# A change to a kernel

A Trainium2 kernel in raw Bass. Each change is traced through the code before it is run; then its result is given, and at the end why.

## The inputs

From the reference program:

~~~python
kernel_name = 'mk_seq_preln_d1_jaxref_r2_7df2fe'
_drawn_inputs = setup_inputs
def setup_inputs(seed: int=0):
    np.random.seed(seed)
    _w = jnp.asarray
    def _L0_attn_setup():
        import jax, jax.numpy as jnp
        import numpy as np
        from jax import lax
        N_EMBD = 512
        N_HEAD = 16
        HEAD_DIM = N_EMBD // N_HEAD
        EPS = 1e-06
        B, T = (4, 1024)
        def _feature_map(x):
            return jax.nn.elu(x) + 1.0
        key = jax.random.key(seed)
        ks = jax.random.split(key, 5)
        scale = 1.0 / np.sqrt(N_EMBD)
        return {'x': jax.random.normal(ks[0], (B, T, N_EMBD), jnp.float32), 'W_attn': jax.random.normal(ks[1], (N_EMBD, 3 * N_EMBD), jnp.float32) * scale, 'b_attn': jax.random.normal(ks[2], (3 * N_EMBD,), jnp.float32) * 0.01, 'W_proj': jax.random.normal(ks[3], (N_EMBD, N_EMBD), jnp.float32) * scale, 'b_proj': jax.random.normal(ks[4], (N_EMBD,), jnp.float32) * 0.01}
    _L0_attn_in = _L0_attn_setup()
    def _L0_ffn_setup():
        import jax, jax.numpy as jnp
        import numpy as np
        FP8_MAX = 448.0
        SCALE = 1.0
        _FP8_DTYPE = getattr(jnp, 'float8_e4m3fn', jnp.float16)
        def quantize_e4m3(t, scale):
            return jnp.clip(t / scale, -FP8_MAX, FP8_MAX).astype(_FP8_DTYPE)
        key = jax.random.key(seed)
        kx, kw = jax.random.split(key)
        B, N, C, F = (8, 2048, 512, 512)
        x = jax.random.normal(kx, (B, N, C), dtype=jnp.float32)
        weight = jax.random.normal(kw, (F, C), dtype=jnp.float32) * 0.02
        bias = jnp.zeros((F,), dtype=jnp.float32)
        return {'x': x, 'weight': weight, 'bias': bias}
    _L0_ffn_in = _L0_ffn_setup()
    _d = {'L0_attn_x': _L0_attn_in['x'], 'L0_attn_W_attn': _L0_attn_in['W_attn'], 'L0_attn_b_attn': _L0_attn_in['b_attn'], 'L0_attn_W_proj': _L0_attn_in['W_proj'], 'L0_attn_b_proj': _L0_attn_in['b_proj'], 'L0_ffn_weight': _L0_ffn_in['weight'], 'L0_ffn_bias': _L0_ffn_in['bias']}
    _x0 = _d['L0_attn_x']
    _d['L0_attn_x'] = jax.random.normal(jax.random.fold_in(jax.random.key(seed), 1), (8, 1024, 512), dtype=_x0.dtype)
    del _x0
    return _d
def setup_inputs(seed=0):
    import zlib
    import numpy as np
    out = dict(_drawn_inputs(seed))
    spreads = {'L0_ffn_bias': (0.0, 0.1)}
    factors = {'L0_attn_b_attn': 4.521, 'L0_attn_b_proj': 4.684}
    for name, (base, spread) in spreads.items():
        noise = np.random.default_rng([zlib.crc32(name.encode()), seed]).standard_normal(out[name].shape)
        drawn = base * np.exp(spread * noise) if base else spread * noise
        out[name] = jnp.asarray(drawn.astype(out[name].dtype))
    for name, factor in factors.items():
        out[name] = (out[name] * factor).astype(out[name].dtype)
    return out
~~~

## The kernel

This version passes the check below.

~~~python
from contextlib import ExitStack
import concourse.bass as bass
from concourse import mybir
ALU = mybir.AluOpType
ACT = mybir.ActivationFunctionType
AX = mybir.AxisListType
F32 = mybir.dt.float32
F32R = mybir.dt.float32r
F16 = mybir.dt.float16
BF16 = mybir.dt.bfloat16
F8 = mybir.dt.float8e4
I32 = mybir.dt.int32
D = 512
B = 8
T = 1024
P = 128
NT = B * T // P
NB = NT // 4
PER = T // P
LN_EPS = 1e-5
DEN_EPS = 1e-6
NX = 14
NR = 3
MASK_DVE = 1
DIRECT = 3
class Queues:
    ENGINES = ("pe", "act", "dve", "pool", "sp")
    def __init__(self):
        self.ops = {e: [] for e in self.ENGINES}
        self.count = {e: 0 for e in self.ENGINES}
    def do(self, eng, fn, *waits, tick=True):
        self.ops[eng].append((waits, fn, tick and (eng, 1)))
        if tick:
            self.count[eng] += 1
            return eng, self.count[eng]
        return None
    def dma(self, eng, fn, name, value, *waits):
        self.ops[eng].append((waits, fn, (name, 16)))
        return name, value
    def run(self, eng, e, sems):
        seen = {}
        for waits, fn, tick in self.ops[eng]:
            for name, value in waits:
                if seen.get(name, 0) < value:
                    e.wait_ge(sems[name], value)
                    seen[name] = value
            ins = fn(e)
            if tick:
                ins.then_inc(sems[tick[0]], tick[1])
def build(nc, x_d, wa_d, ba_d, wp_d, bp_d, wf_d, bf_d, out_d):
    ctx = ExitStack()
    with ctx:
        def sb(name, shape, dt):
            return ctx.enter_context(nc.sbuf_tensor(name, shape, dt))
        def psum(name):
            return ctx.enter_context(nc.psum_tensor(name, [P, 512], F32))
        xs = sb("xs", [P, NX, D], F32)
        xn = sb("xn", [P, 2, D], F32)
        xnhl = sb("xnhl", [P, 4, 2, D], F16)
        xt = sb("xt", [P, 8, D], F16)
        qkv = [sb(f"qkv{i}", [P, 12, D], F32) for i in range(2)]
        ktok = sb("ktok", [P, 2, D], F32)
        rel = sb("rel", [P, 2, D], F32)
        sm = sb("sm", [P, 4, D], F32)
        state = sb("state", [P, 2, D], F32)
        delta = sb("delta", [P, D], F32)
        cum = sb("cum", [P, 2, D], F32)
        carry = sb("carry", [P, 4], F32)
        qch = sb("qch", [P, D], F32R)
        qcl = sb("qcl", [P, D], F32R)
        rden = [sb(f"rden{i}", [P, 4, D], F32) for i in range(2)]
        y = sb("y", [P, D], F32)
        yh = sb("yh", [P, 2, D], F16)
        yl = sb("yl", [P, 2, D], F16)
        x2 = sb("x2", [P, 2, D], F32)
        x28 = sb("x28", [P, D], F8)
        x2b = sb("x2b", [P, 2, D], BF16)
        x2t = sb("x2t", [P, 2, 4, P], BF16)
        o16 = sb("o16", [P, 2, D], F16)
        wh = sb("wh", [P, 4, 3 * D], F16)
        wl = sb("wl", [P, 4, 3 * D], F16)
        wph = sb("wph", [P, 4, D], F16)
        wpl = sb("wpl", [P, 4, D], F16)
        wft = sb("wft", [P, 4, D], BF16)
        causal = sb("causal", [P, P], BF16)
        blk = sb("blk", [P, P], F32)
        blkr = sb("blkr", [P, P], F32R)
        ident = sb("ident", [P, P], F32)
        bqk = sb("bqk", [P, 8], F32)
        bv = sb("bv", [P, D], F32)
        bp = sb("bp", [P, D], F32)
        bf = sb("bf", [P, D], F32)
        half = sb("half", [P, 1], F32)
        st1 = sb("st1", [P, 4, 12], F32)
        st2 = sb("st2", [P, 4, 12], F32)
        wm = sb("wm", [P, 26], F32)
        R = [psum(f"R{i}") for i in range(NR)]
        S = [psum(f"S{i}") for i in range(4)]
        Y = psum("Y")
        xth, xtl = xt[:, 0:4, :], xt[:, 4:8, :]
        UP_W, UP_P = wm[:, 5:6], wm[:, 12:13]
        UN_W, UN_V, UN_P = wm[:, 4:5], wm[:, 19:20], wm[:, 24:25]
        q = Queues()
        do = q.do
        dma_sems = ["wa0", "wa1", "wa2", "wa3", "wp", "wf", "bias", "xt0", "xt1", "xt2", "xt3", "x2t0", "x2t1"] + [f"xi{i}" for i in range(NX)] + [f"xo{i}" for i in range(NX)]
        sems = {n: ctx.enter_context(nc.semaphore(f"s_{n}")) for n in [*Queues.ENGINES, *dma_sems]}
        tok = {}
        ring = {"n": 0, "free": [()] * NR}
        def take():
            r = ring["n"] % NR
            ring["n"] += 1
            return r, ring["free"][r]
        def give(r, *tokens):
            ring["free"][r] = tokens
        def group(r, frees, mms, *waits):
            last = None
            for i, (o, a, b, start, stop) in enumerate(mms):
                last = do("pe", lambda e, o=o, a=a, b=b, s=start, t=stop: e.matmul(
                    o, a, b, start=s, stop=t, skip_group_check=True),
                    *(waits if i == 0 else ()), *(frees if i == 0 else ()), tick=i == len(mms) - 1)
            return last
        def transposes(r, frees, ins, *waits):
            last = None
            for i, a in enumerate(ins):
                last = do("pe", lambda e, a=a, i=i: e.transpose(R[r][:, i * P:(i + 1) * P], a, ident[:, :]),
                          *(waits if i == 0 else ()), *(frees if i == 0 else ()), tick=i == len(ins) - 1)
            return last
        def four(t):
            return t.rearrange("p (g m) -> p g m", g=4)
        def over(t):
            return t.unsqueeze(1).broadcast_to([P, 4, P])
        def load_x(m):
            i = m % NX
            waits = (tok["store", m - NX],) if m >= NX else (tok["wpl"],) if m >= NX - 4 else ()
            tok["load", m] = q.dma("sp", lambda e: e.dma_start(xs[:, i, :], x_d[m * P:(m + 1) * P, :]),
                                   f"xi{i}", 16 * (m // NX + 1), *waits)
        raw = qkv[1][:, :, :].rearrange("p a n -> p (a n)").rearrange("p (k n) -> p k n", k=4)
        raw_p = xs[:, NX - 4:NX, :]
        x32 = sm
        for m in range(4):
            load_x(m)
        for k in range(4):
            tok["wa", k] = q.dma("sp", lambda e, k=k: e.dma_start(raw[:, k, :], wa_d[k * P:(k + 1) * P, :]),
                                 f"wa{k}", 16)
        q.dma("act", lambda e: e.dma_start(bqk[:, :], ba_d[0:2 * D].rearrange("(i p) -> p i", p=P),
                                           allow_slow_non_contiguous=True), "bias", 16)
        q.dma("act", lambda e: e.dma_start(bp[:, :], bp_d.partition_broadcast(P)), "bias", 32)
        q.dma("act", lambda e: e.dma_start(bv[:, :], ba_d[2 * D:3 * D].partition_broadcast(P)), "bias", 48)
        tok["bias"] = q.dma("act", lambda e: e.dma_start(bf[:, :], bf_d.partition_broadcast(P)), "bias", 64)
        tok["wf"] = q.dma("sp", lambda e: e.dma_start(rden[1][:, :, :], wf_d.rearrange("(k p) n -> p k n", p=P)),
                          "wf", 16)
        for m in range(4, 10):
            load_x(m)
        tok["wp"] = q.dma("sp", lambda e: e.dma_start(raw_p, wp_d.rearrange("(k p) n -> p k n", p=P)),
                          "wp", 16)
        z = do("pool", lambda e: e.memset(ident[:, :], 0.0))
        tok["ident"] = do("pool", lambda e: e.affine_select(
            out=ident[:, :], in_=ident[:, :], compare_op=ALU.not_equal, fill=1.0, base=0,
            pattern=[[-1, P]], channel_multiplier=1), z)
        z = do("pool", lambda e: e.memset(causal[:, :], 1.0))
        tok["causal"] = do("pool", lambda e: e.affine_select(
            out=causal[:, :], in_=causal[:, :], compare_op=ALU.is_ge, fill=0.0, base=0,
            pattern=[[1, P]], channel_multiplier=-1), z)
        z = do("pool", lambda e: e.memset(blk[:, :], 0.0))
        for h in range(4):
            z = do("pool", lambda e, h=h: e.memset(blk[32 * h:32 * h + 32, 32 * h:32 * h + 32], 1.0), z)
        tok["blk"] = z
        tok["blkr"] = do("act", lambda e: e.activation(blkr[:, :], blk[:, :], ACT.Copy), z)
        tok["half"] = do("pool", lambda e: e.memset(half[:, :], -0.5), z)
        def norm(src, dst, st, key, n, ready, reuse):
            row = st[:, n % 4, :]
            free = (tok[key, n - 4],) if n >= 4 else ()
            a = do("dve", lambda e: e.bn_stats(row[:, 0:6], src), ready, *free)
            a = do("dve", lambda e: e.bn_aggr(row[:, 6:8], row[:, 0:6]), a)
            do("dve", lambda e: e.tensor_scalar(row[:, 8:9], row[:, 6:7], -1.0, None, ALU.mult), a, tick=False)
            a = do("dve", lambda e: e.tensor_scalar(row[:, 9:10], row[:, 7:8], LN_EPS, None, ALU.add))
            a = do("pool", lambda e: e.tensor_tensor(row[:, 10:11], row[:, 9:10], half[:, :], ALU.pow), a, tok["half"])
            tok[key, n] = do("pool", lambda e: e.tensor_scalar(
                dst, src, row[:, 8:9], row[:, 10:11], ALU.add, ALU.mult), a, *reuse)
        def ln1(m):
            i = m % NX
            reuse = () if m < 2 else (tok["t1", m - 2],) if m < 6 else (tok["xnl", m - 2],)
            norm(xs[:, i, :], xn[:, m % 2, :], st1, "xn", m, tok["load", m], reuse)
        def ln1_parts(m):
            hi, lo = xnhl[:, m % 4, 0, :], xnhl[:, m % 4, 1, :]
            reuse = (tok["xt", m - 4],) if m >= 8 else ()
            a = do("act", lambda e: e.activation(hi, xn[:, m % 2, :], ACT.Copy), tok["xn", m], *reuse)
            tok["xnl", m] = do("dve", lambda e: e.tensor_tensor(lo, xn[:, m % 2, :], hi, ALU.subtract), a, *reuse)
        def add_bp(m):
            i = m % NX
            tok["xb", m] = do("pool", lambda e: e.tensor_tensor(xs[:, i, :], xs[:, i, :], bp[:, :], ALU.add),
                              tok["xn", m], tok["bias"])
        def t1(m):
            j, t = divmod(m, 4)
            cols = slice(t * P, (t + 1) * P)
            if j:
                tok["xt", m] = q.dma("sp", lambda e: e.dma_start(
                    xt[:, :, cols], xnhl[:, t, :, :].rearrange("p a n -> p (a n)"), transpose=True),
                    f"xt{t}", 16 * j, tok["xnl", m], tok["qkv", j - 1, 8 + t])
                return
            r, free = take()
            tok["t1", m] = transposes(r, free, [xn[:, m % 2, k * P:(k + 1) * P] for k in range(4)],
                                      tok["xn", m], tok["ident"])
            tok["x32", m] = do("act", lambda e: e.activation(x32[:, :, cols], four(R[r][:, :]), ACT.Copy),
                               tok["t1", m])
            give(r, tok["x32", m])
        def t1_parts(m):
            cols = slice(m * P, (m + 1) * P)
            a = do("act", lambda e: e.activation(xth[:, :, cols], x32[:, :, cols], ACT.Copy), tok["x32", m])
            tok["xt", m] = do("dve", lambda e: e.tensor_tensor(xtl[:, :, cols], x32[:, :, cols], xth[:, :, cols],
                                                               ALU.subtract), a)
        def proj_qkv(j, i):
            dst = qkv[j % 2]
            r, free = take()
            mms = []
            last_use = (tok["av", 4 * j - 5],) if j >= 2 else ()
            if i < 8:
                cols = slice(i * P, (i + 1) * P)
                direct = j == 0 and i < DIRECT
                for k in range(4):
                    for a, b in ((raw, x32),) if direct else ((wh, xth), (wh, xtl), (wl, xth)):
                        mms.append((R[r][:, :], a[:, k, cols], b[:, k, :], not mms, False))
                mms[-1] = (*mms[-1][:4], True)
                if direct:
                    waits = [tok["x32", t] for t in range(4)] + [tok["wa", k] for k in range(4)]
                    un = 1.0
                else:
                    waits = [tok["xt", 4 * j + t] for t in range(4)] + [tok["w", i // 2], tok["up_w"]]
                    un = UN_W
                tok["qkv", j, i] = group(r, free, mms, *waits)
                reuse = last_use + ((tok["qc", j - 2, i % 4],) if j >= 2 else ())
                e1 = do("act", lambda e: e.activation(dst[:, i, :], R[r][:, :], ACT.Exp, scale=un,
                                                      bias=bqk[:, i:i + 1]),
                        tok["qkv", j, i], tok["bias"], *reuse)
                u = tok.get("nrel", 0)
                tok["nrel"] = u + 1
                a = do("act", lambda e: e.activation(rel[:, u % 2, :], R[r][:, :], ACT.Relu, scale=un,
                                                     bias=bqk[:, i:i + 1]),
                       *((tok["phi_n", u - 2],) if u >= 2 else ()))
                give(r, a)
                tok["phi", j, i] = tok["phi_n", u] = do("dve", lambda e: e.scalar_tensor_tensor(
                    dst[:, i, :], dst[:, i, :], 1.0, rel[:, u % 2, :], ALU.min, ALU.add), a)
            else:
                t = i - 8
                cols = slice(t * P, (t + 1) * P)
                for k in range(4):
                    for a, b in ((xth, wh), (xth, wl), (xtl, wh)):
                        mms.append((R[r][:, :], a[:, k, cols], b[:, k, 2 * D:], not mms, len(mms) == 11))
                tok["qkv", j, i] = group(r, free, mms, tok["xt", 4 * j + t], tok["w", 5])
                tok["v", j, t] = do("dve", lambda e: e.scalar_tensor_tensor(
                    dst[:, i, :], R[r][:, :], UN_V, bv[:, :], ALU.mult, ALU.add),
                    tok["qkv", j, i], tok["up_w"], tok["bv"], *last_use)
                give(r, tok["v", j, t])
        def denominators(j, g):
            src = qkv[j % 2]
            u = 4 * j + g
            c = cum[:, g % 2, :]
            start = 0.0 if j % 2 == 0 else carry[:, g:g + 1]
            reuse = (tok["qcl", u - 2],) if u >= 2 else ()
            a = do("dve", lambda e: e.tensor_tensor_scan(c, src[:, 4 + g, :], src[:, 4 + g, :], start,
                                                         ALU.add, ALU.bypass),
                   tok["phi", j, 4 + g], *reuse, *((tok["carry", j - 1, g],) if j % 2 else ()))
            if j % 2 == 0:
                a = tok["carry", j, g] = do("dve", lambda e: e.tensor_copy(carry[:, g:g + 1], c[:, D - 1:D]), a)
            tok["qc", j, g] = do("pool", lambda e: e.tensor_tensor(c, c, src[:, g, :], ALU.mult), a,
                                 tok["phi", j, g])
        def den_parts(j, g):
            u = 4 * j + g
            c = cum[:, g % 2, :]
            reuse = (tok["den", u - 1],) if u else ()
            a = do("act", lambda e: e.activation(qch[:, :], c, ACT.Copy), tok["qc", j, g], *reuse)
            tok["qcl", u] = do("dve", lambda e: e.tensor_tensor(qcl[:, :], c, qch[:, :].bitcast(F32), ALU.subtract),
                               a, *reuse)
        def den(j, g):
            u = 4 * j + g
            r, free = take()
            mms = [(R[r][:, :], blkr[:, :], qch[:, :], True, False), (R[r][:, :], blkr[:, :], qcl[:, :], False, True)]
            tok["den", u] = group(r, free, mms, tok["blkr"], tok["qcl", u])
            reuse = (tok["y", 4 * j - 5],) if j >= 2 else (tok["wft"],)
            tok["dene", j, g] = do("act", lambda e: e.activation(rden[j % 2][:, g, :], R[r][:, :], ACT.Copy,
                                                                 bias=DEN_EPS), tok["den", u], *reuse)
            give(r, tok["dene", j, g])
        def invert(j, g, c):
            cols = slice(c * P, (c + 1) * P)
            tok["rden", j, g, c] = do("dve", lambda e: e.reciprocal(rden[j % 2][:, g, cols], rden[j % 2][:, g, cols]),
                                      tok["dene", j, g])
        def parts(n):
            j, c = divmod(n, 4)
            return qkv[j % 2], j, c, slice(c * P, (c + 1) * P)
        def k_tokens(n):
            src, j, c, cols = parts(n)
            if n % PER == PER - 1:
                return
            r, free = take()
            a = transposes(r, free, [src[:, 4 + g, cols] for g in range(4)],
                           *(tok["phi", j, 4 + g] for g in range(4)))
            tok["ktok", n] = do("act", lambda e: e.activation(ktok[:, n % 2, :], R[r][:, :], ACT.Copy), a,
                                *((tok["delta", n - 2],) if ("delta", n - 2) in tok else ()))
            give(r, tok["ktok", n])
        def scores(n, groups):
            src, j, c, cols = parts(n)
            mm = {}
            for g in groups:
                for h in range(4):
                    rows = slice(32 * h, 32 * h + 32)
                    free = (tok["s_read", n - 1, h],) if n and g == 0 else ()
                    mm[h] = do("pe", lambda e, g=g, h=h, rows=rows: e.matmul(
                        S[h][:, g * P:(g + 1) * P], src[rows, 4 + g, cols], src[rows, g, cols],
                        start=True, stop=True),
                        tok["phi", j, g], tok["phi", j, 4 + g], *free, tick=g == 3)
            if 3 not in groups:
                return
            for h in range(4):
                reuse = (tok["av", n - 1],) if n else (tok["xt", 3], tok["qkv", 0, DIRECT - 1])
                if h < MASK_DVE:
                    tok["s_read", n, h] = tok["sm", n, h] = do("dve", lambda e, h=h: e.tensor_tensor(
                        four(sm[:, h, :]), four(S[h][:, :]), over(causal[:, :]), ALU.mult),
                        mm[h], tok["causal"], *reuse)
                else:
                    a = do("act", lambda e, h=h: e.activation(sm[:, h, :], S[h][:, :], ACT.Copy), mm[h], *reuse)
                    tok["s_read", n, h] = a
                    tok["sm", n, h] = do("pool", lambda e, h=h: e.affine_select(
                        out=four(sm[:, h, :]), in_=four(sm[:, h, :]), compare_op=ALU.is_ge, fill=0.0, base=0,
                        pattern=[[0, 4], [1, P]], channel_multiplier=-1), a)
        def update(n):
            src, j, c, cols = parts(n)
            if n % PER == PER - 1:
                return
            r, free = take()
            mms = [(R[r][:, g * P:(g + 1) * P], ktok[:, n % 2, g * P:(g + 1) * P],
                    src[:, 8 + c, g * P:(g + 1) * P], True, True) for g in range(4)]
            tok["delta", n] = group(r, free, mms, tok["ktok", n], tok["v", j, c])
            new = state[:, (n + 1) % 2, :]
            reuse = (tok["av", n - 1],) if n else ()
            if n % PER == 0:
                a = do("dve", lambda e: e.tensor_tensor(four(new), four(R[r][:, :]), over(blk[:, :]), ALU.mult),
                       tok["delta", n], tok["blk"], *reuse)
                tok["state", n + 1] = a
            else:
                a = do("dve", lambda e: e.tensor_tensor(four(delta[:, :]), four(R[r][:, :]), over(blk[:, :]),
                                                        ALU.mult),
                       tok["delta", n], *((tok["added"],) if "added" in tok else ()))
                tok["state", n + 1] = tok["added"] = do("pool", lambda e: e.tensor_tensor(
                    new, state[:, n % 2, :], delta[:, :], ALU.add), a, tok["state", n], *reuse)
            give(r, a)
        def values(n):
            src, j, c, cols = parts(n)
            first = n % PER == 0
            free = (tok["y", n - 1],) if n else ()
            if not first:
                for g in range(4):
                    do("pe", lambda e, g=g: e.matmul(
                        Y[:, g * P:(g + 1) * P], state[:, n % 2, g * P:(g + 1) * P], src[:, g, cols],
                        start=g == 0, stop=False, skip_group_check=True), tok["state", n], *free, tick=False)
            for g in range(4):
                for h in range(4):
                    col = (4 * g + h) * 32
                    a = do("pe", lambda e, g=g, h=h, col=col: e.matmul(
                        Y[32 * h:32 * h + 32, g * P:(g + 1) * P], src[:, 8 + c, col:col + 32],
                        sm[:, h, g * P:(g + 1) * P], start=first and g == 0, stop=True, skip_group_check=True),
                        tok["sm", n, h], tok["v", j, c], *free, tick=g == 3 and h == 3)
            tok["av", n] = a
            reuse = (tok["yl", n - 1], tok["yh", n - 1]) if n else ()
            tok["y", n] = do("dve", lambda e: e.tensor_tensor(four(y[:, :]), four(Y[:, :]),
                                                                  rden[j % 2][:, :, cols], ALU.mult),
                             a, *(tok["rden", j, g, c] for g in range(4)), *reuse)
            reuse = (tok["proj", n - 2],) if n >= 2 else ()
            tok["yh", n] = do("act", lambda e: e.activation(yh[:, n % 2, :], y[:, :], ACT.Copy), tok["y", n], *reuse)
            tok["yl", n] = do("pool", lambda e: e.tensor_tensor(
                yl[:, n % 2, :], y[:, :], yh[:, n % 2, :], ALU.subtract), tok["yh", n], *reuse)
        def proj(n):
            r, free = take()
            mms = []
            for g in range(4):
                for a, b in ((yh, wph), (yh, wpl), (yl, wph)):
                    mms.append((R[r][:, :], a[:, n % 2, g * P:(g + 1) * P], b[:, g, :], not mms, len(mms) == 11))
            tok["proj", n] = group(r, free, mms, tok["yl", n], tok["wpl"])
            x = xs[:, n % NX, :]
            a = do("dve", lambda e: e.scalar_tensor_tensor(x, R[r][:, :], UN_P, x, ALU.mult, ALU.add),
                   tok["proj", n], tok["xb", n])
            give(r, a)
            norm(x, x2[:, n % 2, :], st2, "x2", n, a, (tok["x28", n - 2] if n >= 2 else tok["wf_tmp"],))
            tok["x1b", n] = do("pool", lambda e: e.tensor_tensor(x, x, bf[:, :], ALU.add), tok["x2", n])
        def t2(n):
            i = n % 2
            if n >= NT - 2:
                r, free = take()
                a = transposes(r, free, [x2[:, i, k * P:(k + 1) * P] for k in range(4)], tok["x2", n])
                a = tok["x28", n] = do("act", lambda e: e.activation(x28[:, :], R[r][:, :], ACT.Copy, saturate=False),
                                       a, tok["x2b", n - 1])
                give(r, a)
                tok["x2t", n] = tok["x2b", n] = do("act", lambda e: e.activation(
                    x2t[:, i, :, :], four(x28[:, :]), ACT.Copy), a, tok["ffn", n - 2])
                return
            a = tok["x28", n] = do("act", lambda e: e.activation(x28[:, :], x2[:, i, :], ACT.Copy, saturate=False),
                                   tok["x2", n], *((tok["x2b", n - 1],) if n else ()))
            tok["x2b", n] = do("act", lambda e: e.activation(x2b[:, i, :], x28[:, :], ACT.Copy), a,
                               *((tok["x2t", n - 2],) if n >= 2 else ()))
            tok["x2t", n] = q.dma("sp", lambda e: e.dma_start(x2t[:, i, :, :], x2b[:, i, :], transpose=True),
                                  f"x2t{i}", 16 * (n // 2 + 1), tok["x2b", n],
                                  *((tok["ffn", n - 2],) if n >= 2 else ()))
        def ffn(n):
            r, free = take()
            mms = [(R[r][:, :], x2t[:, n % 2, k, :], wft[:, k, :], k == 0, k == 3) for k in range(4)]
            tok["ffn", n] = group(r, free, mms, tok["x2t", n], tok["wft"])
            a = do("act", lambda e: e.activation(o16[:, n % 2, :], R[r][:, :], ACT.Copy), tok["ffn", n],
                   *((tok["out", n - 2],) if n >= 2 else ()))
            give(r, a)
            x = xs[:, n % NX, :]
            tok["out", n] = do("dve", lambda e: e.tensor_tensor(x, o16[:, n % 2, :], x, ALU.add), a, tok["x1b", n])
            tok["store", n] = q.dma("sp", lambda e: e.dma_start(out_d[n * P:(n + 1) * P, :], x),
                                    f"xo{n % NX}", 16 * (n // NX + 1), tok["out", n])
        def pow2(dst, src, *waits):
            return do("dve", lambda e: e.tensor_scalar(dst.bitcast(I32), src.bitcast(I32), 0x7F800000, None,
                                                       ALU.bitwise_and), *waits)
        def peak(src, dst, *waits):
            return do("dve", lambda e: e.tensor_reduce(dst, src, AX.X, ALU.max, apply_absolute_value=True), *waits)
        def scale(at, top, free):
            a = do("pool", lambda e: e.partition_all_reduce(wm[:, at + 1:at + 2], wm[:, at:at + 1], P,
                                                            bass.bass_isa.ReduceOp.absmax), top, free)
            tok["pool_ready"] = do("pool", lambda e: e.memset(wm[:, at + 6:at + 7], 0.0), a)
            a = do("dve", lambda e: e.tensor_scalar(wm[:, at + 2:at + 3], wm[:, at + 1:at + 2], 2.0 ** -80, 2.0 ** 80,
                                                    ALU.max, ALU.min), a)
            a = pow2(wm[:, at + 3:at + 4], wm[:, at + 2:at + 3], a)
            a = do("dve", lambda e: e.tensor_scalar(wm[:, at + 4:at + 5], wm[:, at + 3:at + 4], 2.0 ** -13, None,
                                                    ALU.mult), a)
            return do("dve", lambda e: e.reciprocal(wm[:, at + 5:at + 6], wm[:, at + 4:at + 5]), a)
        ln1(0)
        for m in range(4):
            if m < 3:
                ln1(m + 1)
            t1(m)
        for k in range(4):
            a = peak(raw[:, k, :], wm[:, 20 + k:21 + k], tok["wa", k])
            if k > 0:
                t1_parts(k - 1)
        a = peak(wm[:, 20:24], wm[:, 0:1], a)
        tok["up_w"] = scale(0, a, tok["blk"])
        t1_parts(3)
        def attn_weight(i):
            cols = slice(i * 256, (i + 1) * 256)
            a = do("act", lambda e: e.activation(wh[:, :, cols], raw[:, :, cols], ACT.Copy, scale=UP_W),
                   tok["up_w"])
            tok["w", i] = do("dve", lambda e: e.scalar_tensor_tensor(
                wl[:, :, cols], raw[:, :, cols], UP_W, wh[:, :, cols], ALU.mult, ALU.subtract), a)
        def v_scale():
            a = peak(bv[:, :], wm[:, 14:15], tok["bias"], tok["up_w"])
            a = do("dve", lambda e: e.scalar_tensor_tensor(wm[:, 15:16], wm[:, 3:4], 2.0 * D, wm[:, 14:15],
                                                           ALU.mult, ALU.add), a)
            a = pow2(wm[:, 16:17], wm[:, 15:16], a)
            a = do("dve", lambda e: e.tensor_scalar(wm[:, 17:18], wm[:, 16:17], 2.0 ** -14, None, ALU.mult), a)
            a = do("dve", lambda e: e.reciprocal(wm[:, 18:19], wm[:, 17:18]), a)
            do("dve", lambda e: e.tensor_tensor(wm[:, 19:20], wm[:, 4:5], wm[:, 18:19], ALU.mult), a, tick=False)
            do("dve", lambda e: e.tensor_tensor(wm[:, 24:25], wm[:, 11:12], wm[:, 17:18], ALU.mult), a, tick=False)
            tok["bv"] = do("dve", lambda e: e.tensor_scalar(bv[:, :], bv[:, :], wm[:, 18:19], None, ALU.mult))
        def proj_scale():
            a = peak(raw_p.rearrange("p k n -> p (k n)"), wm[:, 7:8], tok["wp"])
            tok["up_p"] = scale(7, a, tok["pool_ready"])
        def proj_weight():
            a = do("act", lambda e: e.activation(wph[:, :, :], raw_p, ACT.Copy, scale=UP_P), tok["up_p"])
            tok["wpl"] = do("dve", lambda e: e.scalar_tensor_tensor(wpl[:, :, :], raw_p, UP_P, wph[:, :, :],
                                                                    ALU.mult, ALU.subtract), a)
        def ffn_weight():
            w = rden[1][:, :, :]
            lo = x2[:, 0, :].bitcast(F8).rearrange("p (k n) -> p k n", k=4)
            hi = x2[:, 1, :].bitcast(F8).rearrange("p (k n) -> p k n", k=4)
            tmp = rden[0][:, :, :]
            a = do("dve", lambda e: e.tensor_scalar(lo, w, 240.0, -240.0, ALU.min, ALU.max, saturate=False),
                   tok["wf"])
            yield
            a = do("dve", lambda e: e.tensor_scalar(tmp, w, 0.5, 224.0, ALU.mult, ALU.min))
            a = do("dve", lambda e: e.tensor_scalar(hi, tmp, -224.0, None, ALU.max, saturate=False), a)
            yield
            b = do("pool", lambda e: e.tensor_tensor(w, w, w, ALU.mult), a)
            a = do("dve", lambda e: e.scalar_tensor_tensor(tmp, hi, 2.0, lo, ALU.mult, ALU.subtract), a)
            yield
            b = do("dve", lambda e: e.tensor_scalar(w, w, 128.0 * 128.0, None, ALU.is_gt), b)
            a = do("pool", lambda e: e.tensor_tensor(tmp, tmp, w, ALU.mult), a, b)
            yield
            a = do("pool", lambda e: e.tensor_tensor(w, tmp, lo, ALU.add), a)
            tok["wf_tmp"] = a
            yield
            for k in range(4):
                r, free = take()
                b = transposes(r, free, [w[:, f, k * P:(k + 1) * P] for f in range(4)], a, tok["ident"])
                tok["wft"] = do("act", lambda e, r=r, k=k: e.activation(wft[:, k, :], R[r][:, :], ACT.Copy), b)
                give(r, tok["wft"])
            yield
        weight = ffn_weight()
        for m in range(4):
            add_bp(m)
        proj_qkv(0, 0)
        attn_weight(2)
        next(weight)
        proj_qkv(0, 1)
        attn_weight(3)
        next(weight)
        attn_weight(1)
        proj_qkv(0, 2)
        next(weight)
        ln1(4)
        attn_weight(4)
        ln1(5)
        proj_qkv(0, 4)
        attn_weight(5)
        proj_qkv(0, 5)
        proj_scale()
        v_scale()
        next(weight)
        proj_qkv(0, 6)
        ln1_parts(4)
        ln1_parts(5)
        ln1(6)
        ln1(7)
        proj_qkv(0, 7)
        next(weight)
        attn_weight(0)
        proj_qkv(0, 3)
        for t in range(4):
            proj_qkv(0, 8 + t)
            if t == 0:
                ln1_parts(6)
                ln1_parts(7)
            t1(4 + t)
        next(weight)
        k_tokens(0)
        denominators(0, 0)
        denominators(0, 1)
        order = (0, 4, 1, 5, 2, 6, 3, 7, 8, 9, 10, 11)
        follow = {i: [] for i in range(14)}
        for g in range(4):
            i = 2 * g + 2
            follow[i + 3].append((den, g))
            for c in range(4):
                follow[i + 4 + c // 2].append((invert, g, c))
            follow[i].append((denominators, g))
            follow[i + 1].append((den_parts, g))
        def ahead_of(j, i):
            if j < NB:
                proj_qkv(j, order[i])
                run(follow[i], j)
        def run(steps, j):
            for fn, *args in steps:
                fn(j, *args)
        first = ([(den_parts, 0)],
                 [(den, 0), (denominators, 2), (den_parts, 1)],
                 [(den, 1), (denominators, 3), (den_parts, 2)],
                 [(den, 2), (den_parts, 3)],
                 [(den, 3)] + [(invert, g, 0) for g in range(4)])
        for n in range(NT + 2):
            j, c = divmod(n, 4)
            if n < NT:
                last = c == 3 and j + 2 < NB
                if n + 8 < NT:
                    ln1(n + 8)
                    add_bp(n + 8)
                now = first if n == 0 else ((),) * 5
                scores(n, (0, 1))
                run(now[0], 0)
                if c == 0 and j:
                    run(follow[12], j)
                if last:
                    t1(4 * j + 8)
                ahead_of(j + 1, 3 * c)
                if c == 0 and j:
                    run(follow[13], j)
                run(now[1], 0)
                scores(n, (2, 3))
                run(now[2], 0)
                if n + 8 < NT:
                    ln1_parts(n + 8)
                if n == 0:
                    proj_weight()
                    for m in range(4, 8):
                        add_bp(m)
                if last:
                    t1(4 * j + 9)
                ahead_of(j + 1, 3 * c + 1)
                run(now[3], 0)
                if last:
                    t1(4 * j + 10)
            if n == NT:
                proj(NT - 1)
            if 2 <= n:
                t2(n - 2)
            if n < NT:
                update(n)
                if n + 1 < NT:
                    k_tokens(n + 1)
                if j == 0 and c:
                    for g in range(4):
                        invert(0, g, c)
                ahead_of(j + 1, 3 * c + 2)
                if last:
                    t1(4 * j + 11)
                if n + 10 < NT:
                    load_x(n + 10)
                run(now[4], 0)
                values(n)
            if 2 <= n:
                ffn(n - 2)
            if 1 <= n < NT:
                proj(n - 1)
        q.ops["sp"].append(([tok["store", n] for n in range(NT - NX, NT)], None, None))
        block = ctx.enter_context(nc.Block())
        @block.sync
        def _(e):
            last = q.ops["sp"].pop()
            q.run("sp", e, sems)
            for name, value in last[0]:
                e.wait_ge(sems[name], value)
        @block.scalar
        def _(e):
            q.run("act", e, sems)
        @block.vector
        def _(e):
            q.run("dve", e, sems)
        @block.gpsimd
        def _(e):
            q.run("pool", e, sems)
        @block.tensor
        def _(e):
            q.run("pe", e, sems)
_INS = ["L0_attn_x", "L0_attn_W_attn", "L0_attn_b_attn", "L0_attn_W_proj", "L0_attn_b_proj", "L0_ffn_weight",
        "L0_ffn_bias"]
def kernel(**inputs):
    import numpy as np
    import concourse.bacc as bacc
    from concourse.bass_utils import run_bass_kernel_spmd
    nc = bacc.Bacc("TRN2", target_bir_lowering=False, num_devices=1)
    arrays, args = {}, []
    for name in _INS:
        a = np.ascontiguousarray(inputs[name])
        if name == "L0_attn_x":
            a = a.reshape(B * T, D)
        arrays[f"in_{name}"] = a
        args.append(nc.dram_tensor(f"in_{name}", a.shape, mybir.dt.from_np(a.dtype), kind="ExternalInput").ap())
    args.append(nc.dram_tensor("out_0", (B * T, D), F32, kind="ExternalOutput").ap())
    build(nc, *args)
    r = run_bass_kernel_spmd(nc, [arrays], core_ids=[0])
    return r.results[0]["out_0"].reshape(B, T, D)
~~~

## The check

Each version is built for the chip and then run in the instruction-level simulator with its race detector on. The run must end, and the outputs must be finite and agree with the reference within bounds. A version can fail by a data race, a semaphore race, a deadlock, NaN or inf, wrong values, a read of memory that it has not written, or a refusal by the build. The simulator fills memory that was never written with NaN and refuses most reads of bytes that still belong to an earlier tile.

## Change 1, to the kernel above

~~~diff
--- before.py
+++ after.py
@@ -63,7 +63,6 @@
         rel = sb("rel", [P, 2, D], F32)
         sm = sb("sm", [P, 4, D], F32)
         state = sb("state", [P, 2, D], F32)
-        delta = sb("delta", [P, D], F32)
         cum = sb("cum", [P, 2, D], F32)
         carry = sb("carry", [P, 4], F32)
         qch = sb("qch", [P, D], F32R)
@@ -165,6 +164,7 @@
         for h in range(4):
             z = do("pool", lambda e, h=h: e.memset(blk[32 * h:32 * h + 32, 32 * h:32 * h + 32], 1.0), z)
         tok["blk"] = z
+        tok["zeros"] = do("pool", lambda e: e.memset(state[:, :, :], 0.0))
         tok["blkr"] = do("act", lambda e: e.activation(blkr[:, :], blk[:, :], ACT.Copy), z)
         tok["half"] = do("pool", lambda e: e.memset(half[:, :], -0.5), z)
         def norm(src, dst, st, key, n, ready, reuse):
@@ -327,21 +327,25 @@
             if n % PER == PER - 1:
                 return
             r, free = take()
-            mms = [(R[r][:, g * P:(g + 1) * P], ktok[:, n % 2, g * P:(g + 1) * P],
-                    src[:, 8 + c, g * P:(g + 1) * P], True, True) for g in range(4)]
+            mms = [(R[r][32 * h:32 * h + 32, 32 * g:32 * g + 32], ktok[:, n % 2, at:at + 32], src[:, 8 + c, at:at + 32],
+                    True, True) for g in range(4) for h in range(4) for at in [(4 * g + h) * 32]]
             tok["delta", n] = group(r, free, mms, tok["ktok", n], tok["v", j, c])
-            new = state[:, (n + 1) % 2, :]
-            reuse = (tok["av", n - 1],) if n else ()
-            if n % PER == 0:
-                a = do("dve", lambda e: e.tensor_tensor(four(new), four(R[r][:, :]), over(blk[:, :]), ALU.mult),
-                       tok["delta", n], tok["blk"], *reuse)
-                tok["state", n + 1] = a
-            else:
-                a = do("dve", lambda e: e.tensor_tensor(four(delta[:, :]), four(R[r][:, :]), over(blk[:, :]),
-                                                        ALU.mult),
-                       tok["delta", n], *((tok["added"],) if "added" in tok else ()))
-                tok["state", n + 1] = tok["added"] = do("pool", lambda e: e.tensor_tensor(
-                    new, state[:, n % 2, :], delta[:, :], ALU.add), a, tok["state", n], *reuse)
+            waits = [tok["delta", n], tok["zeros"]]
+            if n:
+                waits.append(tok["av", n - 1])
+            if n % PER:
+                waits.append(tok["state", n])
+            for h in range(4):
+                rows = slice(32 * h, 32 * h + 32)
+                fresh = R[r][rows, 0:P].rearrange("p (g m) -> p g m", g=4)
+                new = four(state[rows, (n + 1) % 2, :])[:, :, rows]
+                old = four(state[rows, n % 2, :])[:, :, rows]
+                if n % PER == 0:
+                    a = do("dve", lambda e, new=new, fresh=fresh: e.tensor_copy(new, fresh), *waits, tick=h == 3)
+                else:
+                    a = do("dve", lambda e, new=new, old=old, fresh=fresh: e.tensor_tensor(new, fresh, old, ALU.add),
+                           *waits, tick=h == 3)
+            tok["state", n + 1] = a
             give(r, a)
         def values(n):
             src, j, c, cols = parts(n)
~~~

### Trace

1. The diff, hunk by hunk.
- Hunk 1 removes the SBUF tensor `delta` ([128, 512] fp32).
- Hunk 2 adds a Pool `memset` of both slots of `state` to 0.0, with token `tok["zeros"]`. It adds one tick to the `pool` semaphore and sits between the last `blk` memset and the `half` memset.
- Hunk 3 rewrites `update(n)`. Four 128×128 matmuls become sixteen 32×32-output matmuls into ring bank `R[r]`. Four DVE instructions per tile write the diagonal blocks of `state`. The Pool add, `tok["added"]` and the wait on `tok["blk"]` go.

2. Does `delta` survive elsewhere? The remaining uses are the token key `tok["delta", n]` in `k_tokens` and `update`, and `update` still sets it. No name dangles, and SBUF use falls by 2 KiB per partition.

3. The memset and the `pool` counts. Tokens come from `self.count[eng]`, so every later value shifts consistently. `blkr` and `half` still wait on `z`, the last `blk` memset. No earlier instruction touches `state`, and the Pool neighbours write `blk` and `half` only. The first DVE write of `state` waits on `tok["zeros"]`. The first read is `values(1)` on PE, which waits on `tok["state", 1]`, a DVE tick issued behind that wait. Slot 0 is first written in `update(1)`, also behind it. The memset is therefore complete before any other access.

4. Matmul shapes. `at = (4*g + h)*32` runs 0, 32, …, 480.
- g=0, h=0: the stationary operand is `ktok[:, n%2, 0:32]` ([128 tokens, 32]), the moving one `src[:, 8+c, 0:32]`, the output `R[r][0:32, 0:32]`.
- g=1, h=2: `at` = 192, output `R[r][64:96, 32:64]`.
- g=3, h=3: `at` = 480, output `R[r][96:128, 96:128]`.

`ktok` holds the four transposes at columns g·128, so column `at` is head 4g+h of k, and the same columns of v are the same head. The output is k_head^T v_head, with the k dimension on partitions. Operands are fp32 in SBUF, the output is fp32 in PSUM, and output partitions start at 0, 32, 64 or 96. The Trainium skill, "TensorE: Matmul & The Clock Gate", allows those four column-tile positions, taken from the output's start partition. The sixteen outputs cover `R[r][0:128, 0:128]` exactly once.

5. Do sixteen `start=True` matmuls in one bank spoil one another? The Trainium skill, "PSUM — Partial Sum Buffer", states that the first-matmul flag clears the written-bits over the bank and the quadrants written, and leaves the data. Each matmul here has start and stop set, so each overwrites its own block and nothing later accumulates. The block g=0 keeps its data when g=1 clears the bits of quadrant h. The same page warns that different row tiles must not write one bank together, while different column tiles may. All sixteen contract over partitions 0–127, one row tile, so the warning does not apply.

6. Completion of the group. `group` puts the waits and `frees` on matmul 0 and the tick on matmul 15. Matmuls complete in program order by the TensorE page cited in step 4, so `tok["delta", n]` covers all sixteen. `k_tokens(n+2)` waits on it before overwriting `ktok[:, n%2]`. For n=8, `("delta", 6)` exists. For n=9, `("delta", 7)` does not, and slot 1 was last read by `delta` 5, which precedes `delta` 6 on PE; ACT already waited for that one at n=8.

7. Do the views line up? `fresh` is `R[r][rows, 0:128]` as [32, 4, 32], element (p, g, m) at column 32g+m. `new` is `four(state[rows, slot, :])[:, :, rows]`, [32, 4, 32], element (p, g, m) at column 128g+32h+m. For h=2, g=1 that is partitions 64–95, columns 192–223, the diagonal block that the `blk` mask kept before. Off-diagonal blocks are never written after the memset and stay 0.0, which `values` needs when it loads `state[:, n%2, g*P:(g+1)*P]` whole. The DVE add has one PSUM input and one SBUF input, and `fresh`, `old` and `new` all start at partition 32h. `fresh` reads only columns 0–127, all written in step 4.

8. The recurrence by hand.
- n=0 copies into slot 1.
- n=1 writes slot 0 = fresh + slot 1.
- n=6 writes slot 1 = fresh + slot 0.
- n=7 returns early.
- n=8 copies into slot 1, replacing all sixteen blocks, and `values(8)` has `first` true and skips `state`.
- n=62 writes slot 1, read by `values(63)`.

`tok["state", n]` is requested only for `n % PER` nonzero, and `update(n-1)` then ran and set it.

9. Only h=3 ticks. Is the tick valid for h=0..2? The Trainium skill, "PSUM — Partial Sum Buffer", gives the VectorE queue as strict FIFO and says an engine-attached increment fires on completion of its instruction. It warns against increments on sequencer-only instructions; this one rides on a datapath instruction. The four instructions touch disjoint partitions in `state` and disjoint quadrants of `R[r]`, so none reads another's output. The read of `old` in the next `update` has an explicit wait on `tok["state", n]`. The skill does not state in so many words that a later DVE completion implies the earlier ones; FIFO execution on the one datapath is what this rests on, and it is the thinnest point so far.

10. Write-after-read on `new`, slot (n+1)%2.
- PE read it in `values(n-1)`. Those matmuls precede the one that ticks `tok["av", n-1]`, which `waits` holds.
- DVE read it as `old` in `update(n-1)`, and wrote it in `update(n-2)`. For `n % PER` nonzero the wait on `tok["state", n]` closes both.
- For n=8 that wait is absent. Slot 1 was written by `update(6)` and read by `values(7)`. `tok["av", 7]` follows PE's wait on `tok["state", 7]`, so the chain closes through PE.

11. The bank and the removed waits. `give(r, a)` hands out the h=3 tick, so the next PE write to `R[r]` waits for the reads. Only DVE reads this bank in `update`, after the PE group ends, so no two engines meet in it. `tok["added"]` guarded only `delta`. `tok["blk"]` guarded a read of `blk` that is gone. The removed Pool add waited on DVE and on `tok["av", n-1]`. The next Pool instructions (`denominators`, `yl`, `norm`) carry their own waits on `phi`, `yh`, `proj` and the DVE chain, and `yl` waits through `yh` on a later `av`.

12. Deadlock and semaphores. Every new wait names a token issued earlier in program order: `delta` n, `zeros`, `av` n−1, `state` n. Engine semaphores are incremented by one engine only, and no DMA semaphore changes.

13. Weighing. Shapes, indices and zero fill match the old masked result, with the same fp32 products and sums. No fault certain on every schedule was found. The riskiest new access is the PE read of `state` blocks written by the unticked h=0..2 instructions, closed by `tick=h == 3` with `tok["state", n + 1] = a`. Next comes the slot-1 overwrite at n=8, closed by `waits.append(tok["av", n - 1])`. The version is expected to pass; a reported race on the unticked writes is the main residual risk.

Verdict before the run: it passes the check (chance of passing: 85 in 100).

### Result

The version failed with a data race.

~~~text
RaceCondition: Serialization hazard (Pool instruction with Q7 core 0 writing SBUF partitions 96-111 then Pool instruction with Q7 core 6 writing SBUF partitions 96-111): the earlier instruction is Pool instruction #14 and engine Pool is only synchronized with Pool instructions through #13 when the current instruction issues; two Q7 cores both reading, or both writing, the same 16 SBUF partitions at the same time can corrupt data and hang the Pool engine (seen on trn2 hardware). Make the Pool engine wait for the earlier instruction's completion before it issues the current one.
Earlier instruction:
I-5674 :  PL Memset wait:S[s_pool]>=8 out=[dt.float32@blk_set+12384:[[128, 32], [1, 32]]] mode=Const constant=1065353216  update:S[s_pool]++1
Current instruction:
I-5675 :  PL Memset out=[dt.float32@state_set:[[1024, 128], [1, 1024]]] mode=Const constant=0  update:S[s_pool]++1
~~~

## Trying a fix

The earlier instruction, I-5674, is the last `blk` memset (h=3): it waits for `s_pool` at 8 and raises it to 9. It starts at partition 96, and the cores count from an operand's start partition, so core 0 writes partitions 96-111. The current one, I-5675, is the added `state` memset. It starts at partition 0, so core 6 writes 96-111. The line `tok["zeros"] = do("pool", ...)` passes no wait, and the checker finds Pool synchronized only through #13, while I-5674 is its #14. Disjoint tensors do not help, because the clash is over partitions. Before the change `half` followed directly, behind `z`. A repair must put the same wait, `z` = `("pool", 9)`, on the new memset. No other added Pool instruction exists.

~~~diff
--- before.py
+++ after.py
@@ -165,5 +165,5 @@
             z = do("pool", lambda e, h=h: e.memset(blk[32 * h:32 * h + 32, 32 * h:32 * h + 32], 1.0), z)
         tok["blk"] = z
-        tok["zeros"] = do("pool", lambda e: e.memset(state[:, :, :], 0.0))
+        tok["zeros"] = do("pool", lambda e: e.memset(state[:, :, :], 0.0), z)
         tok["blkr"] = do("act", lambda e: e.activation(blkr[:, :], blk[:, :], ACT.Copy), z)
         tok["half"] = do("pool", lambda e: e.memset(half[:, :], -0.5), z)
~~~

The wait for `s_pool` at 9 lets the `state` memset issue only after the h=3 `blk` memset completes. The `half` memset behind it also starts at partition 0, so each core keeps its own partitions. No count or space changes, and the wait names an earlier tick, so it cannot deadlock. The remaining risk is a fault hidden behind the early stop, in the 32-wide matmuls or the unticked DVE writes; both forms already occur in the passing kernel. Chance of passing: 92 in 100.

The patched version passed the check.

The run confirms that the wait on `z` removes the reported clash and that the simulator raises nothing behind it; the patched version was not run on a chip. The patch cures the fault. The try's "must" is too strong: placed after the `half` memset, which already waits on `z` and starts at partition 0, the `state` memset would need no wait of its own. The patch gives up only the overlap of the `state` memset with the last `blk` memset. The `half` memset needed that same wait anyway, and the change's matmuls, DVE writes and zero fill all stay.

## Why change 1 failed

The deciding rule comes from the message: two Q7 cores must not both write the same 16 partitions at once, whichever tensors they write. The Trainium skill, "GPSIMD Engine Reference", adds that consecutive Pool instructions are no barrier between cores. Before the change, the wait on `z` of the `half` memset kept the rule. The message reports corruption and hangs seen on trn2 (not run on a chip here).

The trace in hindsight. Step 3 visited the place and closed it wrongly: "No earlier instruction touches `state`, and the Pool neighbours write `blk` and `half` only." It assumed that Pool instructions on different tensors need no ordering, and never compared their start partitions and ranges. The printed code gave a sign that the step itself noted: `half` waits on `z` although it shares no bytes with `blk`. The new memset was placed between the two without that wait.

Step 3 also called `values(1)` the first read of `state`; `update(1)`, which the code issues earlier, reads slot 1 as `old` on DVE, behind `tok["state", 1]`. The indices in steps 4, 7 and 8 recount correctly. The risk ranked first in steps 9 and 13, the unticked h=0..2 writes, stands unchanged in the patched version, so the simulator did not object to it.

To carry over. When a Pool compute instruction is inserted, compare it with the Pool instructions before and after it. Where two of them both read or both write the same 16 partitions through different cores, because their operands start at different partitions, check that Pool has waited for the earlier one's completion, directly or through an earlier wait, before it issues the later one, even if the tensors differ. A wait on the displaced neighbour that no data explains, like `z` on `half`, likely has to be copied.
